# A change to a kernel

A Trainium2 kernel in Tile for eight cores. Each change is traced through the code before it is run; then its result is given, and at the end why.

## The inputs

From the reference program:

~~~python
kernel_name = 'mk_hybrid_d1_jaxref_r4_0cd301'
~~~

The reference program's inputs, by name, type and shape, before any split over the cores:

~~~text
L0_attn_a_x: bfloat16 [8, 512, 256]
L0_attn_a_w_qkv: bfloat16 [768, 256]
L0_attn_a_w_proj: bfloat16 [256, 256]
L0_attn_b_in_proj_weight: bfloat16 [768, 256]
L0_attn_b_in_proj_bias: bfloat16 [768]
L0_attn_b_rel_pos_keys: bfloat16 [33, 256]
L0_attn_b_out_w: bfloat16 [256, 256]
L0_attn_b_out_b: bfloat16 [256]
L0_ffn_Wq: bfloat16 [256, 256]
L0_ffn_bq: bfloat16 [256]
L0_ffn_Wk: bfloat16 [256, 256]
L0_ffn_bk: bfloat16 [256]
L0_ffn_Wv: bfloat16 [256, 256]
L0_ffn_bv: bfloat16 [256]
L0_ffn_Wo: bfloat16 [256, 256]
L0_ffn_bo: bfloat16 [256]
L0_ffn_router_w: bfloat16 [256, 1]
L0_ffn_router_b: bfloat16 [1]
L0_ffn_W1: bfloat16 [4, 256, 1024]
L0_ffn_b1: bfloat16 [4, 1024]
L0_ffn_W2: bfloat16 [4, 1024, 256]
L0_ffn_b2: bfloat16 [4, 256]
L0_ffn_ln1_g: bfloat16 [256]
L0_ffn_ln1_b: bfloat16 [256]
L0_ffn_ln2_g: bfloat16 [256]
L0_ffn_ln2_b: bfloat16 [256]
~~~

## The kernel

This version passes the check below. Parts that the changes do not touch are left out, as marked.

~~~python
import heapq
import concourse.bass as bass
import concourse.tile as tile
from concourse import mybir
F32 = mybir.dt.float32
F16 = mybir.dt.float16
BF = mybir.dt.bfloat16
I32 = mybir.dt.int32
ACTF = mybir.ActivationFunctionType
ALU = mybir.AluOpType
GROUPS = [list(range(8))]
NT = 4
SEL = 128.0
def input_shard_spec():
    return {"L0_attn_a_x": (("core_a", "core_b", "hbm"), None, None)}
def heads(ap):
    return ap.rearrange("p (h d) -> p h d", d=16)
def flat(ap):
    return ap.rearrange("p a b -> p (a b)")
class Event:
    def __init__(self):
        self.time, self.waiters = None, []
class Planner:
    LAT = {"PE": 300, "ACT": 220, "DVE": 130, "POOL": 220}
    def __init__(self, slots):
        self.free = {e: 0.0 for e in self.LAT}
        self.slots = dict(slots)
        self.later, self.time = [], 0.0
        self.shifts, self.spawned = {}, 0
        self.queue = {k: [] for k in slots}
        self.ready, self.runnable, self.n = [], [], 0
        self.tick = [0.0]
        self.now = 0.0
        self.recent = []
        self.mode = None
        self.fill = None
    def spawn(self, gen, rank, at=0.0):
        self.n += 1
        self.spawned += 1
        c = [rank + self.shifts.get(self.spawned, 0), self.n, max(at, self.now), gen, None]
        if at > self.time:
            self.at(at, lambda: self.runnable.append(c))
        else:
            self.runnable.append(c)
    def at(self, t, do):
        self.n += 1
        heapq.heappush(self.later, (t, self.n, do))
    def acquire(self, c, slot):
        c[2] = max(c[2], self.time)
        if self.slots[slot]:
            self.slots[slot] -= 1
            self.runnable.append(c)
        else:
            self.queue[slot].append(c)
    def release(self, slot):
        q = self.queue[slot]
        self.slots[slot] += 1
        if q:
            q.sort(key=lambda w: (w[0], w[1]))
            self.acquire(q.pop(0), slot)
    def advance(self, c, sent=None):
        while True:
# ... lines 63 to 68 left out
            if kind == "op":
                c[4] = req[1] if isinstance(req[1], dict) else {req[1]: req[2]}
                self.ready.append(c)
                return
# ... lines 73 to 92 left out
    def clock(self, t):
        k = int((t + PHASE) // 3413)
        while len(self.tick) <= k:
            self.tick.append(0.0)
        warm = k > 0 and self.tick[k - 1] >= 3060
        return (0.513 if k > 1 and self.tick[k - 2] >= 3060 else 0.4167) if warm else 0.8333
    def columns(self, t, work):
        cols, weight, mode = work
        clk = self.clock(t)
        if mode != self.mode:
            cols += 200
        elif mode == SCORES:
            cols /= 2
        ns = 10 + cols * clk
        self.mode = None if mode == SCORES and mode == self.mode else mode
        self.tick[int((t + PHASE) // 3413)] += weight
        self.recent.append((t + ns / 2, weight))
        return ns
    def load(self, t):
        self.recent = self.recent[-40:]
        return sum(r[1] for r in self.recent if r[0] > t - 3413)
    def engine(self, c):
        if len(c[4]) == 1:
            return next(iter(c[4]))
        return min(c[4], key=lambda e: max(self.free[e], c[2]) + c[4][e])
    def keep_warm(self, t):
        while True:
            at = max(self.free["PE"], self.fill[1])
            n = min(512, int((t - at - 60) / self.clock(at)) - 64)
            if n < 64 or self.load(min(t, at + 2000)) >= 4000 or self.queue["mm"] or not self.slots["mm"]:
                return
            self.free["PE"] = at + self.columns(at, (n, n, (128, False)))
            self.fill[0](n)
    def idle(self, slot, n):
        return self.slots[slot] >= n and not self.queue[slot]
    def first(self, cs, e):
        if e == "PE":
            lone = [c for c in cs if c[4]["PE"][2] == SCORES]
            if len(lone) == 1 and lone[0][0] >= 30 and self.free["ACT"] > self.free["PE"] + 300 and len(cs) > 1 and self.queue["s"]:
                cs = [c for c in cs if c is not lone[0]]
            return min(cs, key=lambda c: (c[0] + (STICKY if c[4]["PE"][2] != self.mode else 0), c[1]))
        return min(cs, key=lambda c: (c[0], c[1]))
    def run(self):
        while True:
# ... lines 137 to 150 left out
            if self.later and (best is None or self.later[0][0] <= best[0]):
                self.time, _, do = heapq.heappop(self.later)
                do()
                continue
            t, c, e = best
            self.time = max(self.time, t)
            if e == "PE" and self.fill is not None:
                self.keep_warm(t)
            self.ready.remove(c)
            ns = c[4][e] if e != "PE" else self.columns(t, c[4][e])
            self.free[e] = t + ns
            c[2] = t + ns + self.LAT[e]
            self.advance(c, e)
        left = {k: len(q) for k, q in self.queue.items() if q}
        assert not left, left
SCORES = (32, True)
STICKY = 0
PHASE = 1690
def mm(n, cols, side=1, rows=128, extra=0):
    return (n * cols / side + extra, n * cols * rows / 128 / (side if rows == 128 else 1), (rows, side > 1))
def vec(n):
    return 70 + 1.04 * n
class Net:
    def __init__(self, tc, ins, outs):
        self.tc, self.nc = tc, tc.nc
        self.ins = {k[3:]: v[tuple(slice(None) for _ in v.shape)] for k, v in ins.items()}
        self.out = outs[0][:, :, :]
    def mm_tile(self, shape, dtype=F32):
        return self.psum.tile(shape, dtype, name="mm", tag="mm", bufs=4)
    def load(self):
        nc, c, ins = self.nc, self.const, self.ins
        xin = ins["attn_a_x"][0].rearrange("(i p) f -> i p f", p=128)
        self.x = [c.tile([128, 256], F32, name=f"x{t}") for t in range(NT)]
        self.xb = [c.tile([128, 256], BF, name=f"xb{t}") for t in range(NT)]
        self.wa_nat = c.tile([128, 6, 256], BF, name="wa_nat", tag="w_nat")
        wsrc = ins["attn_a_w_qkv"].rearrange("(i p) c -> p i c", p=128)
        nc.sync.dma_start(out=self.xb[0][:], in_=xin[0])
# ... lines 188 to 192 left out
        self.wpa_nat = c.tile([128, 2, 256], BF, name="wpa_nat")
        nc.sync.dma_start(out=self.wpa_nat[:], in_=ins["attn_a_w_proj"].rearrange("(i p) c -> p i c", p=128))
        self.wf_nat = {}
        for n in "qkv":
            t = c.tile([128, 2, 256], BF, name="wf" + n)
            nc.sync.dma_start(out=t[:], in_=ins["ffn_W" + n].rearrange("(i p) o -> p i o", p=128))
            self.wf_nat[n] = t
        ib = ins["attn_b_in_proj_bias"].unsqueeze(0)
        self.brow = c.tile([1, 3, 256], BF, name="brow")
        for k, src in enumerate((ib[:, 0:256], ib[:, 256:512], ins["ffn_bq"].unsqueeze(0))):
            nc.sync.dma_start(out=self.brow[:, k, :], in_=src)
        def bc(name, src, n=256):
            t = c.tile([128, n], BF, name=name)
            nc.sync.dma_start(out=t[:], in_=src.partition_broadcast(128))
            return t
        self.bvf = bc("bvf", ins["ffn_bv"])
        self.bc = bc
    def load_more(self):
        nc, c, ins, bc = self.nc, self.const, self.ins, self.bc
        self.wof = c.tile([128, 4, 256], BF, name="wof")
        nc.gpsimd.memset(self.wof[:], 0.0)
        src = ins["ffn_Wo"].rearrange("(i j d) o -> j d i o", i=4, j=4, d=16)
        for j in range(4):
            nc.sync.dma_start(out=self.wof[32 * j:32 * j + 16, :, :], in_=src[j])
        nc.sync.dma_start(out=self.wof[16:17, 0, :], in_=ins["ffn_bo"].unsqueeze(0))
        self.g1 = bc("g1", ins["ffn_ln1_g"])
        self.b1n = bc("b1n", ins["ffn_ln1_b"])
        self.rw = bc("rw", ins["ffn_router_w"].rearrange("a b -> (a b)"))
        self.rb = bc("rb", ins["ffn_router_b"], 1)
        self.b1nat = c.tile([32, 128], BF, name="b1nat")
        nc.sync.dma_start(out=self.b1nat[:], in_=ins["ffn_b1"].rearrange("e (f p) -> (e f) p", p=128))
        self.b2row = c.tile([1, 4, 256], BF, name="b2row")
        nc.sync.dma_start(out=self.b2row[:], in_=ins["ffn_b2"].unsqueeze(0))
        self.w1 = c.tile([128, 4, 2, 1024], BF, name="w1")
        self.w2 = c.tile([128, 4, 8, 256], BF, name="w2")
# ... lines 228 to 232 left out
        self.wb_nat = c.tile([128, 6, 256], BF, name="wb_nat", tag="w_nat")
        nc.sync.dma_start(out=self.wb_nat[:], in_=ins["attn_b_in_proj_weight"].rearrange("(i p) c -> p i c", p=128))
        self.wpb_nat = c.tile([128, 2, 256], BF, name="wpb_nat")
        nc.sync.dma_start(out=self.wpb_nat[:], in_=ins["attn_b_out_w"].rearrange("(i p) c -> p i c", p=128))
        self.bvb = bc("bvb", ins["attn_b_in_proj_bias"][512:768])
        self.rel_nat = c.tile([33, 4, 32], BF, name="rel_nat")
        nc.gpsimd.memset(self.rel_nat[:], 0.0)
        for h in range(4):
            nc.sync.dma_start(out=self.rel_nat[:, h, 0:16], in_=ins["attn_b_rel_pos_keys"][:, 0:16])
        self.ob_row_src = ins["attn_b_out_b"].unsqueeze(0)
    def consts(self):
        nc, c = self.nc, self.const
        self.zrow = c.tile([128, 128], BF, name="zrow")
        nc.vector.memset(self.zrow[:], 0.0)
        self.id_bf = c.tile([128, 128], BF, name="id_bf")
        self.id_h = c.tile([128, 128], F16, name="id_h")
        for t in (self.id_bf, self.id_h):
            nc.vector.memset(t[:], 0.0)
            nc.gpsimd.affine_select(out=t[:], in_=t[:], pattern=[[-1, 128]], compare_op=ALU.not_equal, fill=1.0, base=0, channel_multiplier=1)
        self.tri = c.tile([128, 128], BF, name="tri")
        nc.vector.memset(self.tri[:], 1.0)
        nc.gpsimd.affine_select(out=self.tri[:], in_=self.tri[:], pattern=[[1, 128]], compare_op=ALU.is_ge, fill=0.0, base=0, channel_multiplier=-1)
        self.ones_row = c.tile([128, 128], BF, name="ones_row")
        nc.vector.memset(self.ones_row[:], 1.0)
        self.ones_col = c.tile([128, 1], F16, name="ones_col")
        nc.vector.memset(self.ones_col[:], 1.0)
        self.eps = c.tile([128, 1], F32, name="eps")
        nc.vector.memset(self.eps[:], 1e-5)
        self.mhalf = c.tile([128, 1], F32, name="mhalf")
        nc.vector.memset(self.mhalf[:], -0.5)
        self.iota4 = c.tile([128, 4], F32, name="iota4")
        for e in range(4):
            nc.vector.memset(self.iota4[:, e:e + 1], float(e))
        self.c512 = c.tile([128, 1], F32, name="c512")
        nc.vector.memset(self.c512[:], 512e-14)
        self.wq_b, self.wk_b = [c.tile([128, 2, 16, 32], BF, name="w" + n) for n in ("q_b", "k_b")]
        self.wq_a, self.wk_a, self.wv_a, self.wv_b = [c.tile([128, 2, 256], BF, name=n) for n in ("wq_a", "wk_a", "wv_a", "wv_b")]
        self.wq_f, self.wk_f = self.wf_nat["q"], self.wf_nat["k"]
        self.wo_a, self.wo_b = [c.tile([128, 4, 256], BF, name=n) for n in ("wo_a", "wo_b")]
        self.wv_f = self.wf_nat["v"]
        self.npad = [c.tile([128, 2, 16, 32], BF, name="npad")] * 2
        self.parity = c.tile([128, 2], F32, name="parity")
        nc.vector.tensor_reduce(self.parity[:], self.id_bf[:].rearrange("p (r e d) -> p e r d", e=2, d=16), axis=mybir.AxisListType.XY, op=ALU.add)
        self.va_a, self.va_f, self.vab = [[c.tile([128, 16, 32], F16, name=f"va_{n}{t}") for t in range(NT)] for n in "afb"]
        self.bpad = self.act.tile([1, 2, 16, 32], BF, name="bpad", tag="every", bufs=2)
        self.bcol = c.tile([128, 2, 4], F32, name="bcol")
        self.bqf = c.tile([128, 2], F32, name="bqf")
        self.vs8 = c.tile([128, 4], F32, name="vs8")
        self.b1c = c.tile([128, 4, 8], BF, name="b1c")
        self.nb1 = c.tile([128, 4, 8], F32, name="nb1")
        self.b1f = c.tile([128, 4, 8], F32, name="b1f")
        self.crow = c.tile([128, 256], F16, name="crow")
        self.b1m = c.tile([128, 4, 8, 32], BF, name="b1m")
        self.pick = c.tile([128, 16, 128], F16, name="pick")
        self.rT = c.tile([128, 15], F16, name="rT")
        self.relk = c.tile([128, 8, 8, 16], F16, name="relk")
        self.sel = c.tile([128, 8, 16], F32, name="sel")
        self.bsel = [c.tile([128, 4, 128], BF, name=f"bsel{w}") for w in range(2)]
        self.selb = c.tile([128, 1], F32, name="selb")
        nc.vector.memset(self.selb[:], -0.25 * SEL * SEL)
        self.rbf = c.tile([128, 1], F32, name="rbf")
        self.quarter = c.tile([128, 1], F32, name="quarter")
        nc.vector.memset(self.quarter[:], 0.25)
        self.rowc = c.tile([128, 1], F16, name="rowc")
        self.rows = c.tile([128, 128], F16, name="rows")
        self.fine = c.tile([128, 20], F16, name="fine")
        self.count = c.tile([128, 16], F32, name="count")
        self.counts = c.tile([128, 8, 16], F32, name="counts")
        self.bad = c.tile([128, 1], I32, name="bad")
        self.chk = c.tile([128, 16], F32, name="chk")
        self.low = c.tile([128, 4], F32, name="low")
    def copy(self, e):
        return {"DVE": self.nc.vector.tensor_copy, "ACT": self.nc.scalar.copy, "POOL": self.nc.gpsimd.tensor_copy}[e]
    def zeros(self, tiles, value, ns, ev):
        for t in tiles:
            yield ("op", "POOL", ns)
            self.nc.gpsimd.memset(t, value)
        if ev is not None:
            yield ("set", ev)
    def transposed(self, nat, i0, evac, ns):
        yield ("acq", "mm")
        yield ("op", "PE", mm(4, 128))
        ps = self.mm_tile([128, 2, 256], BF)
        for a in range(2):
            for i in range(2):
                self.nc.tensor.transpose(ps[:, a, i * 128:(i + 1) * 128], nat[:, i0 + i, a * 128:(a + 1) * 128], self.id_bf[:])
        e = yield ("op", ns)
        evac(self.copy(e), ps)
        yield ("rel", "mm")
    def padded_qk(self, nat, i0, w):
        def evac(copy, ps):
            for a in range(2):
                copy(w[:, a, :, 0:16], heads(ps[:, a]))
        yield from self.transposed(nat, i0, evac, {"DVE": 670, "ACT": 560})
    def plain(self, nat, i0, w):
        yield from self.transposed(nat, i0, lambda copy, ps: copy(w[:], ps[:]), {"DVE": 600, "ACT": 520})
    def padded_out_proj(self, nat, npad, wo, bias):
        nc = self.nc
        yield ("op", "DVE", 280)
        for a in range(2):
            nc.vector.tensor_copy(npad[:, a, :, 0:16], heads(nat[:, a]))
        yield ("acq", "mm")
        yield ("op", "PE", mm(8, 128))
        ps = self.mm_tile([128, 4, 256], BF)
        for i in range(4):
            for a in range(2):
                nc.tensor.transpose(ps[:, i, a * 128:(a + 1) * 128], flat(npad[:, a, 4 * i:4 * i + 4, :]), self.id_bf[:])
        e = yield ("op", {"DVE": 1100, "ACT": 950})
        self.copy(e)(wo[:], ps[:])
        yield ("rel", "mm")
        if bias is not None:
            nc.sync.dma_start(out=wo[16:17, 0, :], in_=bias)
    def prep_a(self, which):
        i0, w = {"q": (0, self.wq_a), "k": (2, self.wk_a), "v": (4, self.wv_a)}[which]
        yield from self.plain(self.wa_nat, i0, w)
        yield ("set", self.ev["w" + which + "_a"])
    def prep_ffn(self):
        nc = self.nc
        yield ("wait", self.ev["zero_f"])
        yield from self.padded_out_proj(self.wpa_nat, self.npad[0], self.wo_a, None)
        yield ("set", self.ev["wo_a"])
        yield ("op", "DVE", 700)
        nc.vector.memset(self.bpad[:], 0.0)
        nc.vector.tensor_copy(self.bpad[:, :, :, 0:16], self.brow[:, 0:2].rearrange("p w (h d) -> p w h d", d=16))
        yield ("acq", "mm")
        yield ("op", "PE", mm(10, 24))
# ... lines 359 to 364 left out
        yield ("op", "DVE", 160)
        nc.vector.tensor_copy(self.bcol[:], ps[:, 0:8].rearrange("p (w i) -> p w i", i=4))
        nc.vector.tensor_copy(self.bqf[:], ps[:, 8:10])
        yield ("rel", "mm")
        yield ("set", self.ev["w_f"])
    def prep_moe(self):
# ... lines 371 to 374 left out
        nc.tensor.transpose(ps[:], self.b1nat[:], self.id_bf[0:32, 0:32])
        yield ("op", "POOL", 990)
        nc.gpsimd.tensor_copy(self.rbf[:], self.rb[:])
        nc.gpsimd.memset(self.b1m[:], 0.0)
        yield ("op", "DVE", 900)
        nc.vector.tensor_copy(self.b1c[:], ps[:].rearrange("p (e f) -> p e f", f=8))
        nc.vector.tensor_scalar(self.nb1[:], self.b1c[:], -1.0, None, ALU.mult)
        nc.vector.tensor_copy(self.b1f[:], self.b1c[:])
        for k in range(4):
            for fh in range(2):
                if k >> fh & 1:
                    nc.vector.tensor_copy(self.b1m[:, :, 4 * fh:4 * fh + 4, k:k + 1], self.b1c[:, :, 4 * fh:4 * fh + 4].unsqueeze(3))
        yield ("rel", "mm")
        yield ("acq", "mm")
# ... lines 389 to 392 left out
        for f in range(8):
            for e in range(4):
                nc.tensor.matmul(ps[32 * e:32 * e + 32, :], lhsT=self.b1m[:, e, f, :], rhs=self.w2[:, e, f, :], start=False, stop=f == 7, skip_group_check=True)
        e2 = yield ("op", {"DVE": vec(256), "ACT": 340})
        self.copy(e2)(self.crow[:], ps[:])
        yield ("rel", "mm")
        for e in range(4):
            yield ("op", "POOL", 1000)
            rows = self.pick[:, 4 * e:4 * e + 4, :]
            nc.gpsimd.memset(rows, 0.0)
            nc.gpsimd.affine_select(out=rows, in_=rows, pattern=[[-1, 4], [0, 128]], compare_op=ALU.not_equal, fill=1.0, base=-32 * e, channel_multiplier=1)
        yield ("set", self.ev["moe"])
    def prep_b(self):
        nc = self.nc
        yield ("wait", self.ev["w_f"])
        yield ("wait", self.ev["zero_b"])
        yield from self.padded_qk(self.wb_nat, 0, self.wq_b)
        yield from self.padded_qk(self.wb_nat, 2, self.wk_b)
        yield from self.plain(self.wb_nat, 4, self.wv_b)
        yield from self.padded_out_proj(self.wpb_nat, self.npad[1], self.wo_b, self.ob_row_src)
        yield ("acq", "mm")
        yield ("op", "PE", mm(1, 128))
        ps = self.mm_tile([128, 34], BF)
        nc.tensor.transpose(ps[:, 0:33], self.rel_nat[:].rearrange("r h d -> r (h d)"), self.id_bf[0:33, 0:33])
        yield ("op", "DVE", 90)
        nc.vector.tensor_copy(self.rT[:], ps[:, 9:24])
        yield ("rel", "mm")
        for t in range(8):
            yield ("op", "DVE", 180)
            nc.vector.tensor_copy(self.relk[:, t], self.rT[:, 7 - t:15 - t].unsqueeze(2).to_broadcast([128, 8, 16]))
        yield ("op", "DVE", 800)
        for j in range(4):
            sl = slice(32 * j, 32 * j + 32)
            nc.vector.tensor_copy(self.sel[sl], self.id_h[sl, 32 * j + 16:32 * j + 32].unsqueeze(1).to_broadcast([32, 8, 16]))
        for k, w in enumerate((0, 1)):
            yield ("op", "DVE", 600)
            for i in range(4):
                nc.vector.tensor_scalar(self.bsel[k][:, i], self.sel[:].rearrange("p t n -> p (t n)"), SEL, self.bcol[:, w, i:i + 1], ALU.mult, ALU.add)
        yield ("set", self.ev["w_b"])
    def stats(self, src, bufs=None):
        nc = self.nc
        st = self.small.tile([128, 6], F32, name="st")
        mv = self.small.tile([128, 2], F32, name="mv")
        ve = self.small.tile([128, 1], F32, name="ve")
        r = self.small.tile([128, 1], F32, name="rstd") if bufs is None else self.small.tile([128, 1], F32, name="rstd", tag="rstd_x", bufs=bufs)
        yield ("op", "DVE", 733)
        nc.vector.bn_stats(st[:], src)
        nc.vector.bn_aggr(mv[:], st[:])
        nc.vector.tensor_scalar(ve[:], mv[:, 1:2], 1e-5, None, ALU.add)
        ev = Event()
        self.plan.spawn(self.power(r, ve, ev), 0)
        return mv, r, ev
    def power(self, r, ve, ev):
        yield ("op", "POOL", 505)
        self.nc.gpsimd.tensor_tensor(r[:], ve[:], self.mhalf[:], ALU.pow)
        yield ("set", ev)
    def ln_plain(self, src, dst, bufs=None):
        mv, r, ev = yield from self.stats(src, bufs)
        yield ("wait", ev)
        yield ("op", "DVE", 260)
        self.nc.vector.tensor_scalar(dst, src, mv[:, 0:1], r[:], ALU.subtract, ALU.mult)
        return mv, r
    def ln_affine(self, src, tmp, g, b, dst):
        nc = self.nc
        mv, r, ev = yield from self.stats(src)
        yield ("op", "DVE", 336)
        nc.vector.scalar_tensor_tensor(tmp, src, mv[:, 0:1], g, ALU.subtract, ALU.mult)
        yield ("wait", ev)
        yield ("op", "DVE", 336)
        nc.vector.scalar_tensor_tensor(dst, tmp, r[:], b, ALU.mult, ALU.add)
    def to_feature(self, src, name):
        nc = self.nc
        yield ("acq", "mm")
        yield ("op", "PE", mm(2, 128))
        ps = self.mm_tile([128, 2, 128], F16)
        for a in range(2):
            nc.tensor.transpose(ps[:, a, :], src[:, a * 128:(a + 1) * 128], self.id_h[:])
        e = yield ("op", {"DVE": 200, "ACT": 300})
        xT = self.act.tile([128, 2, 128], F16, name=name, bufs=5)
        self.copy(e)(xT[:], ps[:])
        yield ("rel", "mm")
        return xT
    def project(self, xT, w):
        nc = self.nc
        yield ("acq", "mm")
        yield ("op", "PE", mm(4, 128))
        ps = self.mm_tile([128, 2, 128])
        for g in range(2):
            for a in range(2):
                nc.tensor.matmul(ps[:, g, :], lhsT=w[:, a, 128 * g:128 * g + 128], rhs=xT[:, a, :], start=a == 0, stop=a == 1)
        return ps
    def queries(self, xT, w, b, name, bufs):
        nc = self.nc
        ps = yield from self.project(xT, w)
        e = yield ("op", {"DVE": vec(256), "ACT": 264 if b is None else 502})
        dst = self.act.tile([128, 2, 128], F16, name=name, bufs=bufs)
        if b is None:
            self.copy(e)(dst[:], ps[:])
        elif e == "DVE":
            nc.vector.tensor_tensor(dst[:], ps[:], b[:].unsqueeze(2).to_broadcast([128, 2, 128]), ALU.add)
        else:
            for g in range(2):
                nc.scalar.activation(dst[:, g], ps[:, g], ACTF.Identity, bias=b[:, g:g + 1])
        yield ("rel", "mm")
        return dst
    def keys(self, xT, w, name, bufs):
        nc = self.nc
        ps = yield from self.project(xT, w)
        e = yield ("op", {"DVE": vec(512), "ACT": 716})
        dst = self.act.tile([128, 2, 2, 128], F16, name=name, bufs=bufs)
        if e == "DVE":
            nc.vector.tensor_tensor(dst[:], ps[:].unsqueeze(1).to_broadcast([128, 2, 2, 128]), self.parity[:].unsqueeze(2).unsqueeze(3).to_broadcast([128, 2, 2, 128]), ALU.mult)
        else:
            for odd in range(2):
                nc.scalar.activation(dst[:, odd], ps[:], ACTF.Identity, scale=self.parity[:, odd:odd + 1])
        yield ("rel", "mm")
        return dst
    def qk(self, xT, w, b, name, bufs):
# ... lines 511 to 517 left out
        dst = self.act.tile([128, 4, 128], F16, name=name, bufs=bufs)
        yield ("op", "DVE", vec(512))
        nc.vector.tensor_tensor(dst[:], ps[:], b, ALU.add)
        yield ("rel", "mm")
        return dst
    def vproj(self, xT, w, bv, va):
# ... lines 524 to 529 left out
        if bv is None:
            e = yield ("op", {"DVE": 200, "ACT": 300})
            self.copy(e)(va[:, :, 0:16], heads(ps[:]))
        else:
            yield ("op", "DVE", vec(256))
            nc.vector.tensor_tensor(va[:, :, 0:16], heads(ps[:]), heads(bv[:]), ALU.add)
        yield ("rel", "mm")
        return va
    def store(self, gen, table, key, ev):
        table[key] = yield from gen
        yield ("set", ev)
    def check_col(self):
        self.nchk += 1
        return self.chk[:, self.nchk - 1:self.nchk]
    def verdict(self):
        nc = self.nc
        yield ("op", "DVE", 700)
        for j in range(1, 4):
            nc.vector.tensor_tensor(self.rowc[:], self.rowc[:] if j > 1 else self.id_h[:, 16:17], self.id_h[:, 32 * j + 16:32 * j + 17], ALU.add)
        nc.vector.tensor_copy(self.rows[:], self.rowc[:].to_broadcast([128, 128]))
        for ev in self.normed:
            yield ("wait", ev)
        yield ("op", "DVE", 400)
        nc.vector.tensor_scalar(self.chk[:], self.chk[:], -512.0, None, ALU.add)
        nc.vector.tensor_tensor(self.chk[:], self.chk[:], self.chk[:], ALU.mult)
        nc.vector.tensor_scalar(self.fine[:, 0:16], self.chk[:], 4.0, None, ALU.is_le)
        nc.vector.tensor_scalar(self.fine[:, 16:20], self.low[:], 1e9, None, ALU.is_le)
# ... lines 557 to 560 left out
        yield ("op", "DVE", 200)
        nc.vector.tensor_reduce(self.count[:, 0:1], ps[:], axis=mybir.AxisListType.X, op=ALU.add)
        nc.vector.tensor_copy(self.count[:, 1:16], self.count[:, 0:1].to_broadcast([128, 15]))
        yield ("rel", "mm")
        yield ("op", "POOL", 1200)
        with self.tc.collective(replica_groups=GROUPS, shared_outs=[self.counts[:]], sems=1, stream="ret") as cc:
            (recv,) = cc.sems
# ... lines 568 to 570 left out
        yield ("op", "DVE", 300)
        nc.vector.tensor_reduce(self.count[:, 0:1], self.counts[:, :, 0], axis=mybir.AxisListType.X, op=ALU.add)
        nc.vector.tensor_scalar(self.bad[:], self.count[:, 0:1], 639.5, None, ALU.is_lt)
    def normalise(self, o, part, vs8):
        nc = self.nc
        OT = self.act.tile([128, 4, 128], F16, name="OT", bufs=3)
        ssh = self.wk.tile([128, 4, 128], F32, name="ssh")
        l = self.wk.tile([128, 4, 128], F32, name="lnS")
        if part is not None:
            yield ("op", "DVE", vec(512))
            nc.vector.tensor_tensor(part[:], part[:], o[:], ALU.add)
            o = part
            yield ("rel", "o")
            yield ("rel", "mm")
        yield ("op", "DVE", vec(512))
        nc.vector.stream_shuffle(ssh[:], o[:], [16] * 32)
        chk = self.check_col()
        done = self.normed[self.nchk - 1]
        if vs8 is None:
            yield ("op", "ACT", 520)
            nc.scalar.activation(l[:], ssh[:], ACTF.Ln)
            yield ("op", "ACT", 520)
            nc.scalar.activation(l[:], l[:], ACTF.Exp, scale=-1.0)
            yield ("op", "DVE", vec(512))
            nc.vector.tensor_tensor_reduce(flat(OT[:]), flat(o[:]), flat(l[:]), 1.0, 0.0, ALU.mult, ALU.add, accum_out=chk)
        else:
            yield ("op", "ACT", 613)
            nc.scalar.activation(l[:], ssh[:], ACTF.Ln, scale=1.0 + 512e-8, bias=self.c512[:])
            yield ("op", "DVE", 2 * vec(512))
            nc.vector.scalar_tensor_tensor(ssh[:], ssh[:], 1e-6, vs8[:].unsqueeze(2).to_broadcast([128, 4, 128]), ALU.add, ALU.mult)
            nc.vector.tensor_tensor(ssh[:], o[:], ssh[:], ALU.add)
            yield ("rel", "o")
            yield ("rel", "mm")
            yield ("op", "ACT", 613)
            low = self.low[:, self.nlow:self.nlow + 1]
            self.nlow += 1
            nc.scalar.activation(l[:], l[:], ACTF.Exp, scale=-1.0, accum_out=low)
            yield ("op", "DVE", vec(512))
            nc.vector.tensor_tensor_reduce(flat(OT[:]), flat(ssh[:]), flat(l[:]), 1.0, 0.0, ALU.mult, ALU.add, accum_out=chk)
        yield ("set", done)
        if part is None and vs8 is None:
            yield ("rel", "o")
            yield ("rel", "mm")
        return OT
    def behind(self, mm, first):
        self.tc.add_manual_dep(mm.ins, first.ins.name, mybir.DependencyInfo(mybir.DependencyClass.NoSync, mybir.DependencyReason.DATA), reason="bank order")
    def sums_tile(self):
        yield ("acq", "o")
        yield ("acq", "mm")
        yield ("op", "PE", mm(1, 60, rows=32))
        o = self.psum.tile([128, 4, 128], F32, name="o", tag="mm", bufs=4)
        self.nc.tensor.matmul(o[:, 0, 0:1], lhsT=self.zrow[0:32, :], rhs=self.zrow[0:32, 0:1], start=True, stop=False, skip_group_check=True)
        return o
    def unit(self, ps, q, kT, jp, diag, ev):
        nc = self.nc
        yield ("acq", "s")
        yield ("op", "PE", mm(8, 128, 2, 32))
        s = self.psum.tile([128, 2, 4, 128], F32, name="s", tag="s", bufs=2)
        for i in range(4):
            for h in range(2):
                sl = slice(32 * (2 * jp + h), 32 * (2 * jp + h) + 32)
                nc.tensor.matmul(s[:, h, i, :], lhsT=kT[sl, i % 2, i // 2, :], rhs=q[sl, i // 2, :], start=True, stop=True)
        yield ("op", "ACT", 910)
        p = self.pp.tile([128, 2, 4, 128], BF, name="p")
        nc.scalar.activation(p[:], s[:], ACTF.Exp, scale=0.25)
        yield ("rel", "s")
        if diag:
            yield ("op", "DVE", 600)
            pv = p[:].rearrange("p h i c -> p (h i) c")
            nc.vector.tensor_tensor(pv, pv, self.tri[:].unsqueeze(1).to_broadcast([128, 8, 128]), ALU.mult)
        ps[jp] = p
        yield ("set", ev)
    def weigh(self, o, va, ps, evs, ev, at=lambda i, j: (i % 2, j // 2, i // 2 * 2 + j % 2)):
        for e in evs:
            yield ("wait", e)
        yield ("op", "PE", mm(16, 128, 4, 128))
        for i in range(4):
            for j in range(4):
                jp, h, k = at(i, j)
                self.nc.tensor.matmul(o[32 * j:32 * j + 32, i, :], lhsT=va[:, 4 * i + j, :], rhs=ps[jp][:, h, k, :], start=False, stop=True, skip_group_check=True)
        yield ("set", ev)
    def shifted(self, o, j, i, q, kv, diag, ev, extra=None):
        nc, n = self.nc, len(kv)
        sl = slice(32 * j, 32 * j + 32)
        yield ("acq", "s")
        yield ("op", "PE", mm(n, 128))
        s = self.psum.tile([128, 2, 4, 128], F32, name="s", tag="s", bufs=2)
        seen = n if diag is None else diag + 1
        if extra is None:
            r = 2 * (i % 2) + j // 2
            rows = slice(32 * r, 32 * r + 32)
            for kt in range(seen):
                nc.tensor.matmul(s[:, 0, kt, :], lhsT=q[rows, i // 2, :], rhs=kv[kt][0][rows, j % 2, i // 2, :], start=True, stop=True)
        else:
            extra(s[:, 0, 0, :], sl, i)
        sc = self.act.tile([128, 4, 128], F32, name="part", bufs=3)
        yield ("op", "DVE", 2000)
        nc.vector.tensor_scalar(sc[:, 0:seen], s[:, 0, 0:seen], 0.25, None, ALU.mult)
        yield ("rel", "s")
        if diag is not None:
            nc.vector.tensor_scalar(sc[:, 0:seen], sc[:, 0:seen], 100.0, -100.0, ALU.min, ALU.max)
            nc.gpsimd.affine_select(out=sc[:, diag, :], in_=sc[:, diag, :], pattern=[[-1, 128]], compare_op=ALU.is_ge, fill=-100.0, base=0, channel_multiplier=1)
            if seen < n:
                nc.vector.memset(sc[:, seen:n], -100.0)
        m = self.small.tile([128, 1], F32, name="top")
        nc.vector.tensor_reduce(m[:], sc[:, 0:n], axis=mybir.AxisListType.XY, op=ALU.max)
        nc.vector.tensor_scalar(m[:], m[:], -1.0, None, ALU.mult)
        yield ("op", "ACT", 600)
        p = self.pp.tile([128, 2, 4, 128], BF, name="p")
# ... lines 680 to 686 left out
        pt = self.pp.tile([128, 2, 4, 128], BF, name="p")
# ... lines 688 to 712 left out
        for ev in evs:
            yield ("wait", ev)
        return o
    def proj_tok(self, OT, wo):
        nc = self.nc
        yield ("acq", "mm")
        yield ("op", "PE", mm(4, 256))
        ps = self.mm_tile([128, 256])
        for i in range(4):
            nc.tensor.matmul(ps[:], lhsT=OT[:, i, :], rhs=wo[:, i, :], start=i == 0, stop=i == 3)
        return ps
    def a_pre(self, t):
        nc, ev = self.nc, self.ev
        xn = self.act.tile([128, 256], F16, name="xn", bufs=5)
        yield from self.ln_plain(self.xb[t][:], xn[:])
        xT = yield from self.to_feature(xn, "xT")
        yield ("wait", ev["wk_a"])
        self.plan.spawn(self.store(self.keys(xT, self.wk_a, "ka", 4), self.ka, t, ev["ka", t]), 10 + t)
        yield ("wait", ev["wq_a"])
        self.plan.spawn(self.store(self.queries(xT, self.wq_a, None, "qa", 4), self.qa, t, ev["qa", t]), 10.1 + t)
        yield ("wait", ev["wv_a"])
        self.plan.spawn(self.store(self.vproj(xT, self.wv_a, None, self.va_a[t]), self.va, t, ev["va", t]), 10.2 + t)
    def a_vsum(self):
# ... lines 736 to 745 left out
        yield ("op", "DVE", 80)
        nc.vector.tensor_scalar(self.vs8[:], ps[:], 1e-8, None, ALU.mult)
        yield ("rel", "mm")
        yield ("set", self.ev["vs8"])
    def a_tile(self, t, f):
        nc, ev = self.nc, self.ev
        yield ("wait", ev["ones_a"])
        yield ("wait", ev["qa", t])
        n = NT if self.shift else t + 1
        for k in range(n):
            yield ("wait", ev["ka", k])
# ... lines 757 to 760 left out
        OT = yield from self.normalise(o, None, self.vs8)
        yield ("wait", ev["wo_a"])
        ps = yield from self.proj_tok(OT, self.wo_a)
        yield ("op", "DVE", vec(256))
        nc.vector.tensor_tensor(self.x[t][:], self.xb[t][:], ps[:], ALU.add)
        yield ("rel", "mm")
        yield from f.pre(t)
    def a2a(self, dst, src, stream):
        with self.tc.collective(replica_groups=GROUPS, shared_outs=[dst[:]], sems=1, stream=stream) as cc:
            (recv,) = cc.sems
            inc = cc.remote_dma_broadcast_einops(dst[:], src[:], remote_sem=recv, rearrange="R (S n) f -> S (R n) f")
            cc.wait_inc(recv, inc, acquire=[dst[:]])
    def b_tile(self, g, f):
        nc, act = self.nc, self.act
        snd = act.tile([128, 256], F16, name="bsnd", bufs=4)
        yield from self.ln_plain(self.x[g][:], snd[:])
        yield ("op", "POOL", 1200)
        rcv = act.tile([128, 256], F16, name="brcv", bufs=4)
        self.a2a(rcv, snd, "fwd")
# ... lines 780 to 782 left out
        both, pair = {}, [Event(), Event()]
        for k, (w, name) in enumerate(((self.wq_b, "qb"), (self.wk_b, "kb"))):
            self.plan.spawn(self.store(self.qk(xT, w, self.bsel[k][:], name, 2), both, k, pair[k]), 1.4)
        for ev in pair:
            yield ("wait", ev)
# ... lines 788 to 805 left out
        OT = yield from self.normalise(o, None, None)
        ps = yield from self.proj_tok(OT, self.wo_b)
        csnd = act.tile([128, 256], F16, name="csnd", bufs=3)
        e = yield ("op", {"DVE": vec(256), "ACT": 300})
        self.copy(e)(csnd[:], ps[:])
        yield ("rel", "mm")
        yield ("op", "POOL", 1200)
        crcv = act.tile([128, 256], F16, name="crcv", bufs=4)
        self.a2a(crcv, csnd, "ret")
        yield ("delay", 1500)
        yield ("op", "DVE", vec(256))
        nc.vector.tensor_tensor(self.x[g][:], self.x[g][:], crcv[:], ALU.add)
        yield from f.pre(g)
    def b_shifted(self, o, qT, kT, va):
        nc = self.nc
        yield ("op", "DVE", 8000)
        qz = [self.act.tile([128, 4, 4, 128], F16, name="qz", tag="every", bufs=2) for _ in range(2)]
        for t in range(8):
# ... lines 824 to 826 left out
            nc.vector.tensor_copy(z[:, :, c], qT[:, :, c])
        def scores(s, sl, i):
            nc.tensor.matmul(s, lhsT=qT[sl, i, :], rhs=kT[sl, i, :], start=True, stop=False)
            half = slice(sl.start, sl.start + 16)
            for t in range(8):
                nc.tensor.matmul(s, lhsT=qz[t // 4][half, t % 4, i, :], rhs=flat(self.relk[half, t]), start=False, stop=t == 7)
        for j in range(4):
            for i in range(4):
                yield from self.shifted(o, j, i, qT, [(kT, va)], None, Event(), scores)
    def b_unit(self, ps, qT, kT, jp, ev):
# ... lines 837 to 839 left out
        s = self.psum.tile([128, 2, 4, 128], F32, name="s", tag="s", bufs=2)
        first = []
        for h in range(2):
            sl = slice(32 * (2 * jp + h), 32 * (2 * jp + h) + 32)
            first.append(nc.tensor.matmul(s[:, h, 0, 0:1], lhsT=self.zrow[sl, :], rhs=self.zrow[sl, 0:1], start=True, stop=False, skip_group_check=True))
        for i in range(4):
            for h in range(2):
                j = 2 * jp + h
                sl = slice(32 * j, 32 * j + 32)
                self.behind(nc.tensor.matmul(s[:, h, i, :], lhsT=kT[sl, i, :], rhs=qT[sl, i, :], start=False, stop=False, skip_group_check=True), first[h])
        for t in range(8):
            for h in range(2):
                j = 2 * jp + h
                sl = slice(32 * j, 32 * j + 16)
                c = slice(16 * t, 16 * t + 16)
                nc.tensor.matmul(s[:, h, :, c], lhsT=flat(self.relk[sl, t]), rhs=qT[sl, :, c], start=False, stop=t == 7, skip_group_check=True)
        yield ("op", "ACT", 1000)
        p = self.pp.tile([128, 2, 4, 128], BF, name="p")
# ... lines 858 to 861 left out
    def out_tile(self, t, mine):
        nc, tc = self.nc, self.tc
        yield ("op", "POOL", 1500)
        every = self.act.tile([128, 8, 256], BF, name="every", bufs=2)
        with tc.collective(replica_groups=GROUPS, shared_outs=[every[:]], sems=1, stream="fwd") as cc:
            (recv,) = cc.sems
            inc = cc.remote_dma_broadcast_einops(every[:], mine[:], remote_sem=recv, repeat="R p f -> S p R f")
            cc.wait_inc(recv, inc, acquire=[every[:]])
        o = self.out.rearrange("r (i p) f -> i p r f", p=128)[t]
        nc.sync.dma_start(out=o[:, 0:4], in_=every[:, 0:4])
        self.done += 1
        (nc.scalar if self.done == NT else nc.sync).dma_start(out=o[:, 4:8], in_=every[:, 4:8])
    def dummy(self, n):
        ps = self.mm_tile([128, n])
        self.nc.tensor.matmul(ps[:], lhsT=self.zrow[:, :], rhs=self.zrow[:, 0:1].to_broadcast([128, n]), start=True, stop=True)
    def network(self, shift):
        self.shift = shift
        plan = self.plan = Planner({"s": 2, "o": 2, "mm": 4, "h": 4, "part": 3, "turn": 1})
# ... lines 880 to 883 left out
        self.ev = {n: Event() for n in weights + ("vs8",)}
# ... lines 885 to 896 left out
        if shift:
# ... lines 898 to 900 left out
            return
        plan.fill = (self.dummy, 1500)
        for n, which in enumerate("kqv"):
            plan.spawn(self.prep_a(which), 5 + n, at=3500)
        plan.spawn(self.prep_ffn(), 16, at=9000)
        plan.spawn(self.prep_moe(), 60, at=30000)
        plan.spawn(self.prep_b(), 61, at=30000)
        plan.spawn(self.verdict(), 80, at=20000)
# ... lines 909 to 912 left out
        E = mybir.EngineType
        with self.tc.manual_schedule(engines={E.PE, E.Activation, E.DVE, E.Pool}):
            plan.run()
    def run(self):
        self.nc.scalar.preload_act_table_set("natural_log_exp_and_others")
        self.load()
        self.consts()
        self.load_more()
        self.network(False)
        bad = self.nc.values_load(self.bad[0:1, 0:1], min_val=0, max_val=1)
        with self.tc.If(bad > 0):
            self.network(True)
class Ffn:
    def __init__(self, net, order, rank, vas, early, then):
        self.early, self.then = early, then
        self.n, self.order, self.rank, self.vas = net, order, rank, vas
        self.q, self.k, self.rstd, self.part = {}, {}, {}, {}
        self.ev = {(n, t): Event() for n in ("q", "k", "v", "part", "att") for t in range(NT)}
    def pre(self, t):
        n, nc = self.n, self.n.nc
        srch = n.act.tile([128, 256], F16, name="xn", bufs=5)
        _, self.rstd[t] = yield from n.ln_plain(n.x[t][:], srch[:], 8)
        xT = yield from n.to_feature(srch, "xT")
        yield ("wait", n.ev["w_f"])
        yield ("wait", n.ev["ones_f"])
        n.plan.spawn(n.store(n.keys(xT, n.wk_f, "kf", 8), self.k, t, self.ev["k", t]), 3)
        n.plan.spawn(n.store(n.queries(xT, n.wq_f, n.bqf, "qf", 8), self.q, t, self.ev["q", t]), 4)
        n.plan.spawn(n.store(n.vproj(xT, n.wv_f, n.bvf, self.vas[t]), {}, t, self.ev["v", t]), 5)
    def start(self, tail, nxt):
        if self.n.shift:
            for i, t in enumerate(self.order):
                self.n.plan.spawn(self.tile(i, t, self.order, self.order[i - 1] if i else None, tail, nxt), 1.5 + self.rank * 0.01)
            return
        for i in range(len(self.early)):
            self.n.plan.spawn(self.partial(i), 45 + self.rank + i)
        seq = [(self.order[i], [t for k, t in enumerate(self.order) if i >= len(self.early) or k not in self.early[i]]) for i in self.then]
        for i, (t, ks) in enumerate(seq):
            self.n.plan.spawn(self.tile(i, t, ks, seq[i - 1][0] if i else None, tail, nxt), 1.5 + self.rank * 0.01)
    def kv(self, ks):
        return [(self.k[k], self.vas[k]) for k in ks]
    def need(self, q, ks):
        yield ("wait", self.ev["q", q])
        for k in ks:
            yield ("wait", self.ev["k", k])
            yield ("wait", self.ev["v", k])
    def partial(self, i):
# ... lines 959 to 963 left out
        o = yield from n.attend(self.q[t], self.kv(ks), 45 + self.rank + i)
        e = yield ("op", {"DVE": vec(512), "ACT": 520})
        part = n.act.tile([128, 4, 128], F32, name="part", bufs=3)
        n.copy(e)(part[:], o[:])
# ... lines 968 to 971 left out
    def tile(self, i, t, ks, before, tail, nxt):
        n, nc = self.n, self.n.nc
        yield from self.need(t, ks)
        o = yield from n.attend(self.q[t], self.kv(ks), 30 + i)
        yield ("set", self.ev["att", t])
        part = None
        if self.order.index(t) < len(self.early) and not n.shift:
            yield ("wait", self.ev["part", t])
            part = self.part[t]
        OT = yield from n.normalise(o, part, None)
        if part is not None:
            yield ("rel", "part")
        ps = yield from n.proj_tok(OT, n.wof)
        r1 = n.act.tile([128, 256], F32, name="r1", bufs=3)
        yield ("op", "DVE", 396)
        nc.vector.scalar_tensor_tensor(r1[:], n.x[t][:], self.rstd[t][:], ps[:], ALU.mult, ALU.add)
        yield ("rel", "mm")
        xm = n.act.tile([128, 256], F32, name="xm", bufs=4)
        yield from n.ln_affine(r1[:], xm[:], n.g1[:], n.b1n[:], xm[:])
        e = yield ("op", {"DVE": 200, "ACT": 300})
        xmh = n.act.tile([128, 256], F16, name="xn", bufs=5)
        n.copy(e)(xmh[:], xm[:])
        xmT = yield from n.to_feature(xmh, "xmT")
        evm, evx = Event(), Event()
        msk = n.small.tile([128, 4], F32, name="msk")
        n.plan.spawn(self.route(xm, msk, evm), 8)
        n.plan.spawn(self.add_bias(t, evx), 70)
        yield ("wait", n.ev["moe"])
        evs = []
        for e in range(4):
            ev = Event()
            evs.append(ev)
            n.plan.spawn(self.expert(e, xm, xmT, msk, evm, ev, 40 + i + e * 0.1), 40 + i + e * 0.1)
        for ev in evs:
            yield ("wait", ev)
        y = n.act.tile([128, 256], F32, name="y", bufs=3)
        yield ("wait", evx)
        dst = n.x[t] if nxt is not None else n.act.tile([128, 256], BF, name="mine", bufs=4)
        yield from n.ln_affine(xm[:], y[:], n.g2[:], n.x[t][:], dst[:])
        yield from tail(t, nxt if nxt is not None else dst)
    def route(self, xm, msk, evm):
        n, nc = self.n, self.n.nc
        sm = n.small
        key = sm.tile([128, 1], F32, name="key")
        junk = n.wk.tile([128, 256], F32, name="junk")
        yield ("op", "DVE", vec(256))
        nc.vector.tensor_tensor_reduce(junk[:], xm[:], n.rw[:], 1.0, 0.0, ALU.mult, ALU.add, accum_out=key[:])
        ki = sm.tile([128, 1], I32, name="ki")
        kf = sm.tile([128, 1], F32, name="kf")
        up = sm.tile([128, 1], F32, name="up")
        kq = sm.tile([128, 1], F32, name="kq")
        g = nc.gpsimd
        def floor(dst, src):
            g.tensor_copy(ki[:], src)
            g.tensor_copy(dst, ki[:])
            g.tensor_scalar(up[:], dst, src, None, ALU.is_gt)
            g.tensor_sub(dst, dst, up[:])
        yield ("op", "POOL", 700)
        g.tensor_add(key[:], key[:], n.rbf[:])
        floor(kf[:], key[:])
        yield ("op", "POOL", 900)
        g.tensor_mul(key[:], kf[:], n.quarter[:])
        floor(kq[:], key[:])
        g.tensor_scalar(kq[:], kq[:], -4.0, kf[:], ALU.mult, ALU.add)
        g.tensor_scalar(msk[:], n.iota4[:], kq[:], None, ALU.is_equal)
        yield ("set", evm)
    def add_bias(self, t, ev):
        n = self.n
        yield ("op", "POOL", 680)
        n.nc.gpsimd.tensor_add(n.x[t][:], n.x[t][:], n.b2n[:])
        yield ("set", ev)
# ... lines 1043 to 1056 left out
    def whole(self, e, xmT, h, took, ev):
        n, nc = self.n, self.n.nc
        yield ("op", "PE", mm(16, 128))
        ps = n.psum.tile([128, 8, 128], F32, name="s", tag="s", bufs=2)
# ... lines 1061 to 1070 left out
    def relu(self, e, fh, ps, h, took, ev):
        n, nc = self.n, self.n.nc
        g = yield ("op", {"DVE": vec(512), "ACT": 1004})
        if g == "DVE":
            took[0] |= 1 << fh
            nc.vector.tensor_tensor(h[:, fh * 4:fh * 4 + 4, :], ps, n.nb1[:, e, fh * 4:fh * 4 + 4].unsqueeze(2).to_broadcast([128, 4, 128]), ALU.max)
        else:
            for f4 in range(4):
                f = fh * 4 + f4
                nc.scalar.activation(h[:, f, :], ps[:, f4, :], ACTF.Relu, bias=n.b1f[:, e, f:f + 1])
        yield ("set", ev)
    def expert(self, e, xm, xmT, msk, evm, ev, rank):
        n, nc = self.n, self.n.nc
        yield ("acq", "h")
        h = n.hp.tile([128, 8, 128], F16, name="h")
# ... lines 1086 to 1118 left out
        net.const, net.act, net.small, net.wk, net.pp, net.hp, net.psum = const, act, small, wk, pp, hp, psum
        net.run()
~~~

## The check

Each version is built for the chip and then run in the instruction-level simulator with its race detector on. The run must end, and the outputs must be finite and agree with the reference within bounds. A version can fail by a data race, a semaphore race, a deadlock, NaN or inf, wrong values, a read of memory that it has not written, or a refusal by the build. The simulator fills memory that was never written with NaN and refuses most reads of bytes that still belong to an earlier tile. Tile gives a tile its slot at its first write; tiles of one tag take their slots in the order in which the code first writes them, while other ready work may be reordered; a deadlock over slots is found when the kernel is built. The race detector takes semaphore waits and drains, with what follows from them, as order. Queue order serves between TensorE's matmuls and transposes, except in the row-tile case below; on another engine it does not order a compute instruction's write after an earlier compute instruction's read, whatever the distance. It also counts as data races, when nothing orders them, two engines on one PSUM bank and 32-partition quadrant, reads included; two matmuls from different row tiles of one tiling mode into one bank and quadrant; and two Pool instructions in which different Q7 cores both read or both write the same 16 partitions, the cores being counted from each operand's start partition. A wait on an engine's compute instruction covers its earlier compute instructions. Most reads of SBUF or PSUM bytes last written under another tensor's name are refused, padding included.

## Change 1, to the kernel above

~~~diff
--- before.py
+++ after.py
@@ -166,6 +166,7 @@
 SCORES = (32, True)
 STICKY = 0
 PHASE = 1690
+MASK = 1600
 def mm(n, cols, side=1, rows=128, extra=0):
     return (n * cols / side + extra, n * cols * rows / 128 / (side if rows == 128 else 1), (rows, side > 1))
 def vec(n):
@@ -323,7 +324,7 @@
         def evac(copy, ps):
             for a in range(2):
                 copy(w[:, a, :, 0:16], heads(ps[:, a]))
-        yield from self.transposed(nat, i0, evac, {"DVE": 670, "ACT": 560})
+        yield from self.transposed(nat, i0, evac, {"DVE": 400, "ACT": 520})
     def plain(self, nat, i0, w):
         yield from self.transposed(nat, i0, lambda copy, ps: copy(w[:], ps[:]), {"DVE": 600, "ACT": 520})
     def padded_out_proj(self, nat, npad, wo, bias):
@@ -337,7 +338,7 @@
         for i in range(4):
             for a in range(2):
                 nc.tensor.transpose(ps[:, i, a * 128:(a + 1) * 128], flat(npad[:, a, 4 * i:4 * i + 4, :]), self.id_bf[:])
-        e = yield ("op", {"DVE": 1100, "ACT": 950})
+        e = yield ("op", {"DVE": 600, "ACT": 904})
         self.copy(e)(wo[:], ps[:])
         yield ("rel", "mm")
         if bias is not None:
@@ -418,33 +419,31 @@
         nc.vector.tensor_copy(self.rT[:], ps[:, 9:24])
         yield ("rel", "mm")
         for t in range(8):
-            yield ("op", "DVE", 180)
-            nc.vector.tensor_copy(self.relk[:, t], self.rT[:, 7 - t:15 - t].unsqueeze(2).to_broadcast([128, 8, 16]))
-        yield ("op", "DVE", 800)
+            yield ("op", "POOL", 250)
+            nc.gpsimd.tensor_copy(self.relk[:, t], self.rT[:, 7 - t:15 - t].unsqueeze(2).to_broadcast([128, 8, 16]))
         for j in range(4):
             sl = slice(32 * j, 32 * j + 32)
-            nc.vector.tensor_copy(self.sel[sl], self.id_h[sl, 32 * j + 16:32 * j + 32].unsqueeze(1).to_broadcast([32, 8, 16]))
+            yield ("op", "POOL", 250)
+            nc.gpsimd.tensor_copy(self.sel[sl], self.id_h[sl, 32 * j + 16:32 * j + 32].unsqueeze(1).to_broadcast([32, 8, 16]))
         for k, w in enumerate((0, 1)):
-            yield ("op", "DVE", 600)
             for i in range(4):
-                nc.vector.tensor_scalar(self.bsel[k][:, i], self.sel[:].rearrange("p t n -> p (t n)"), SEL, self.bcol[:, w, i:i + 1], ALU.mult, ALU.add)
+                yield ("op", "POOL", 350)
+                nc.gpsimd.tensor_scalar(self.bsel[k][:, i], self.sel[:].rearrange("p t n -> p (t n)"), SEL, self.bcol[:, w, i:i + 1], ALU.mult, ALU.add)
         yield ("set", self.ev["w_b"])
     def stats(self, src, bufs=None):
         nc = self.nc
         st = self.small.tile([128, 6], F32, name="st")
         mv = self.small.tile([128, 2], F32, name="mv")
-        ve = self.small.tile([128, 1], F32, name="ve")
         r = self.small.tile([128, 1], F32, name="rstd") if bufs is None else self.small.tile([128, 1], F32, name="rstd", tag="rstd_x", bufs=bufs)
-        yield ("op", "DVE", 733)
+        yield ("op", "DVE", 540)
         nc.vector.bn_stats(st[:], src)
         nc.vector.bn_aggr(mv[:], st[:])
-        nc.vector.tensor_scalar(ve[:], mv[:, 1:2], 1e-5, None, ALU.add)
         ev = Event()
-        self.plan.spawn(self.power(r, ve, ev), 0)
+        self.plan.spawn(self.power(r, mv, ev), 0)
         return mv, r, ev
-    def power(self, r, ve, ev):
+    def power(self, r, mv, ev):
         yield ("op", "POOL", 505)
-        self.nc.gpsimd.tensor_tensor(r[:], ve[:], self.mhalf[:], ALU.pow)
+        self.nc.gpsimd.tensor_scalar(r[:], mv[:, 1:2], 1e-5, -0.5, ALU.add, ALU.pow)
         yield ("set", ev)
     def ln_plain(self, src, dst, bufs=None):
         mv, r, ev = yield from self.stats(src, bufs)
@@ -455,10 +454,10 @@
     def ln_affine(self, src, tmp, g, b, dst):
         nc = self.nc
         mv, r, ev = yield from self.stats(src)
-        yield ("op", "DVE", 336)
+        yield ("op", "DVE", 396)
         nc.vector.scalar_tensor_tensor(tmp, src, mv[:, 0:1], g, ALU.subtract, ALU.mult)
         yield ("wait", ev)
-        yield ("op", "DVE", 336)
+        yield ("op", "DVE", 396)
         nc.vector.scalar_tensor_tensor(dst, tmp, r[:], b, ALU.mult, ALU.add)
     def to_feature(self, src, name):
         nc = self.nc
@@ -596,7 +595,7 @@
         else:
             yield ("op", "ACT", 613)
             nc.scalar.activation(l[:], ssh[:], ACTF.Ln, scale=1.0 + 512e-8, bias=self.c512[:])
-            yield ("op", "DVE", 2 * vec(512))
+            yield ("op", "DVE", 1331)
             nc.vector.scalar_tensor_tensor(ssh[:], ssh[:], 1e-6, vs8[:].unsqueeze(2).to_broadcast([128, 4, 128]), ALU.add, ALU.mult)
             nc.vector.tensor_tensor(ssh[:], o[:], ssh[:], ALU.add)
             yield ("rel", "o")
@@ -635,9 +634,12 @@
         nc.scalar.activation(p[:], s[:], ACTF.Exp, scale=0.25)
         yield ("rel", "s")
         if diag:
-            yield ("op", "DVE", 600)
+            e = yield ("op", {"DVE": 600, "POOL": MASK})
             pv = p[:].rearrange("p h i c -> p (h i) c")
-            nc.vector.tensor_tensor(pv, pv, self.tri[:].unsqueeze(1).to_broadcast([128, 8, 128]), ALU.mult)
+            if e == "POOL":
+                nc.gpsimd.affine_select(out=pv, in_=pv, pattern=[[0, 8], [1, 128]], compare_op=ALU.is_ge, fill=0.0, base=0, channel_multiplier=-1)
+            else:
+                nc.vector.tensor_tensor(pv, pv, self.tri[:].unsqueeze(1).to_broadcast([128, 8, 128]), ALU.mult)
         ps[jp] = p
         yield ("set", ev)
     def weigh(self, o, va, ps, evs, ev, at=lambda i, j: (i % 2, j // 2, i // 2 * 2 + j % 2)):
~~~

### Trace

1. Hunks, in order.
- `MASK = 1600`: a planner cost, no buffer.
- `padded_qk`, `padded_out_proj`: only the costs of the evacuation change.
- `prep_b`: eight `relk` copies, four `sel` copies and eight `bsel` scalings move from DVE to Pool, each its own op. They touch `rT`, `relk`, `id_h`, `sel`, `bcol`, `bsel`.
- `stats`/`power`: tile `ve` and its DVE add go. Pool reads `mv[:, 1:2]` and computes add then pow into `r`.
- `ln_affine`, `normalise`: only costs change.
- `unit`: the diagonal mask may run as a Pool `affine_select` in place on `p`.

2. Cost hunks. `engine()` and `run` use these numbers to order ops. Does a different cost break a dependency? `wait`, `set`, `acq` and `rel` stay in the same places, and semaphores come from the traced accesses. The planner's inner lines are partly left out (`advance`, `run`), so the exact new order cannot be formed, but nothing printed ties a data dependency to the old numbers.

3. `power`. The old code wrote `ve = var + 1e-5` and raised it to `mhalf`. The new line, `tensor_scalar(r[:], mv[:, 1:2], 1e-5, -0.5, ALU.add, ALU.pow)`, computes (var + 1e-5)^-0.5 with two fp32 immediates: the same value. `mv` is written by `bn_aggr` on DVE, and `power` is spawned after that op is issued. All operands are in SBUF, so the rule that GpSimd cannot touch PSUM is kept.

4. Slot life of `mv`. Pool is now a reader of `mv`. Could reuse of tag `mv` be blocked? `ln_plain` waits for `ev`, then reads `mv[:, 0:1]` and `r` together, so that DVE reader already followed the power. `ln_affine` reads `mv` on DVE before waiting, so there the Pool read may be last; yet for its input `power` depends only on the already issued `bn_aggr` and has rank 0. The wait runs from a later DVE write to an earlier-issued Pool op, with no cycle through this pair. `mhalf` stays written and is simply not read by `power`.

5. `unit`. Is the select the same mask as `tri`? `tri` was built from ones with pattern `[[1, 128]]`, multiplier -1, `is_ge`: keep where c - p >= 0. The new call has `[[0, 8], [1, 128]]` over `pv` of shape [128, 8, 128], base 0, multiplier -1: again c - p >= 0, for each of the 8 blocks. For p=0 every column stays; for p=64 columns 64 to 127 stay; for p=127 only column 127 stays. `p` was wholly written by the Exp activation and is in SBUF. `e = yield` receives the engine name because `run` calls `self.advance(c, e)`, and `LAT` has `POOL`. All 128 partitions are used from partition 0, so core k keeps partitions 16k to 16k+15.

6. `relk` on Pool. t=0 reads `rT[:, 7:15]`, t=4 reads `rT[:, 3:11]`, t=7 reads `rT[:, 0:8]`: 8 columns each within 15, broadcast to [128, 8, 16] and matching `relk[:, t]`. `rT` is fully written by DVE from `ps[:, 9:24]`, 15 columns. Input and output start at partition 0: core 2 reads and writes partitions 32 to 47, core 3 reads and writes 48 to 63, and so on to core 7.

7. `sel` on Pool. The loop, by hand:
- j=0: `sl` is 0:32, source `id_h[0:32, 16:32]`; cores 0 and 1 serve partitions 0 to 31.
- j=1: `sl` is 32:64, source `id_h[32:64, 48:64]`. Cores are counted from each operand's start partition, so core 0 reads and writes 32 to 47 and core 1 serves 48 to 63.
- j=3: `sl` is 96:128, source `id_h[96:128, 112:128]`; core 0 serves 96 to 111 and core 1 serves 112 to 127.
Shapes and values are right: [32, 8, 16] each, and all 128 partitions of `sel` are covered before `bsel` reads it.

8. Does the core shift meet an unordered earlier Pool instruction? The `relk` copy t=7 has core 2 reading `rT` and writing `relk` on partitions 32 to 47. The `sel` copy j=1 has core 0 reading `id_h` and writing `sel` on 32 to 47. Different Q7 cores thus read, and write, the same 16 partitions: the listed Pool race, which names partitions rather than equal bytes.

9. Is there a wait between them? `sel` j=1 depends on `id_h`, written in `consts` long before, and on nothing from `relk`; it shares no byte with `relk` or `rT`. So no data dependency calls for a wait on `relk` t=7. The j=0 copy in between carries no such dependency either. The Trainium skill's GPSIMD Engine Reference states that consecutive Pool instructions are not a barrier between the Q7 cores: a core starts N+1 once its own share of N is done. Queue order therefore does not close this.

10. Could interleaved work close it? Each copy is a separate `yield`, so a mask or a rank 0 `power` op waiting on DVE may fall between. Such a wait orders `relk` t=7 only if DVE had by that instruction waited, directly or through another engine, on a Pool instruction at or after t=7. That can occur by chance for some pairs. It adds hazard as well: an interleaved full-height Pool op with core 2 on partitions 32 to 47 is itself a partner for the next `sel` copy. For j=2, core 0 takes 64 to 79 against core 4 of preceding full ops; for j=3, 96 to 111 against core 6. Every one of the three that follows such an interleaved op would need that op covered by a wait or an explicit drain.

11. After the loop: `bsel` k=0, i=0 reads `sel[:]` over 128 partitions, so core 2 reads 32 to 47, written by core 0 in j=1. That is a true read after write, which Tile's tracking turns into a wait on the last `sel` copy, covering earlier ones. This direction closes. The earlier `affine_select` on `id_h` is also distant, with PE transposes using `id_h` and Pool waits behind them. `bcol[:, w, i:i+1]` is a [128, 1] fp32 scalar written in `prep_ffn` before `w_f`, which `prep_b` awaits. `SEL` is an immediate. `bsel` is BF in SBUF, 128 columns per i, all four i written.

12. Weighing. The pow fusion and the mask hold. The `sel` copies at start partitions 32, 64 and 96 put cores 0 and 1 on partitions that other cores serve in the neighbouring `relk` copies, with no data dependence between them. The forecast is a data race between Pool instructions in `prep_b`, first at `relk` t=7 (or another full-height Pool op) and `sel` j=1. The remaining doubt is whether interleaved waits happen to order every pair.

Verdict before the run: it fails with a data race (chance of passing: 21 in 100).

### Result

The version was refused by the build.

~~~text
AssertionError: tensor_scalar on nc.gpsimd: op0=add and op1=pow must each be one of bypass, add, subtract, mult, max, min, is_equal, is_gt, is_ge, is_le, is_lt, the Pool engine's TENSOR_SCALAR op set (neuron-cc: NCC_IXCG966 "Instruction engine check failed (Pool)"; a bit-vector op pair is a Vector-engine-only form there, NCC_IBIR766). not_equal and the bit-vector ops run on nc.vector.tensor_scalar; divide, pow, mod and abs_max on neither engine's tensor_scalar
~~~

## Trying a fix

The message refuses a `tensor_scalar` on `nc.gpsimd` with op0=add and op1=pow. The only printed call with that pair is in `power`: `tensor_scalar(r[:], mv[:, 1:2], 1e-5, -0.5, ALU.add, ALU.pow)`. The listed Pool set has add but not pow, and the message gives pow to neither engine's `tensor_scalar`. The change set it off by folding the DVE add and the old Pool `tensor_tensor` pow into one call; step 3 checked the value but not the operation. To keep the add off DVE, a repair must form var + 1e-5 without the DVE and raise it by a form that builds. The passing kernel's `tensor_tensor` pow against `self.mhalf` does the second, and an add-only Pool `tensor_scalar` into `r` the first, with no `ve` tile. The other new Pool `tensor_scalar`, for `bsel`, uses mult and add, both allowed.

~~~diff
--- before.py
+++ after.py
@@ -444,5 +444,6 @@
     def power(self, r, mv, ev):
         yield ("op", "POOL", 505)
-        self.nc.gpsimd.tensor_scalar(r[:], mv[:, 1:2], 1e-5, -0.5, ALU.add, ALU.pow)
+        self.nc.gpsimd.tensor_scalar(r[:], mv[:, 1:2], 1e-5, None, ALU.add)
+        self.nc.gpsimd.tensor_tensor(r[:], r[:], self.mhalf[:], ALU.pow)
         yield ("set", ev)
     def ln_plain(self, src, dst, bufs=None):
~~~

Both Pool calls now use forms that the message or the passing kernel allows, and the value is again (var + 1e-5)^-0.5. Both run over all partitions from partition 0, so each core reads back its own share of `r`; no tile is added. The main risk is a hidden fault: the `sel` copies from partitions 32, 64 and 96 use cores 0 and 1 where full-height Pool ops use others, perhaps without a wait. That keeps the forecast near even. Chance of passing: 46 in 100.

The patched version passed the check.

The run confirms that the build accepts the add-only Pool `tensor_scalar` followed by the `tensor_tensor` pow, and that the outputs stay within bounds in the simulator; the patched version was not run on a chip. The patch cures the fault for the check. It gives up only the fusion into one Pool instruction; the add stays off DVE and `ve` stays gone. The feared race was not reported.

## Why change 1 failed

The deciding rule comes from the message: what a Pool `tensor_scalar` accepts is fixed per operation, whatever the shapes, memory or order. Before the change the two operations were kept apart: DVE did the add into `ve`, and Pool raised it with `tensor_tensor(r[:], ve[:], self.mhalf[:], ALU.pow)`, a different instruction form. That separation is what protected these lines.

On a chip. The build refuses this version, so no program exists and nothing reaches a chip.

The trace in hindsight. Step 3 went wrong. It quoted the fused line, confirmed the algebra, the immediates and the absence of PSUM, and never asked whether Pool's `tensor_scalar` takes the operation. Step 12 repeated the error in saying that the pow fusion holds, and so the verdict named a data race where the build refused the instruction. The printed code gave a warning: the old `power` used a [128, 1] tile `mhalf` of -0.5 with `tensor_tensor`, and the existing Pool `tensor_scalar` calls in `route` use only `is_gt`, `mult` with `add`, and `is_equal`.

Steps 7 to 10 forecast a second fault, the `sel` copies on Pool starting at partitions 32, 64 and 96. The patched version keeps those lines, and its run reported no race. Step 8's partition counts are right, and step 10 allowed that interleaved waits might order some pairs. Whether waits ordered every pair, or the rule does not count different tiles, the run does not show.

To carry over. When a change fuses two operations into one instruction or moves an operation to another instruction form, check each ALU operation against the set for that engine and that form. An operation accepted by Pool's `tensor_tensor` may be refused by its `tensor_scalar`.
